# A change to a kernel

A Trainium2 kernel in raw Bass. Each change is traced through the code before it is run; then its result is given, and at the end why.

## The inputs

From the reference program:

~~~python
kernel_name = 'mk_seq_preln_d2_jaxref_r4_e1b466'
~~~

The reference program's inputs, by name, type and shape:

~~~text
L0_attn_x: float32 [1, 2048, 512]
L0_attn_W_xproj: float32 [96, 512]
L0_attn_W_dt: float32 [512, 64]
L0_attn_b_dt: float32 [512]
L0_attn_A_log: float32 [512, 16]
L0_attn_D_param: float32 [512]
L0_ffn_SU_ug: float32 [512]
L0_ffn_SU_dp: float32 [2048]
L0_ffn_Wscale_ug: float32 [4096]
L0_ffn_Wscale_dp: float32 [512]
L0_ffn_W_up: float32 [2048, 512]
L0_ffn_W_gate: float32 [2048, 512]
L0_ffn_W_down: float32 [512, 2048]
L1_attn_W_in: float32 [2048, 512]
L1_attn_conv_w: float32 [1024, 1024]
L1_attn_W_x: float32 [160, 1024]
L1_attn_W_dt: float32 [1024, 128]
L1_attn_b_dt: float32 [1024]
L1_attn_D: float32 [1024]
L1_attn_W_out: float32 [512, 1024]
L1_ffn_gate_w: float32 [64, 512]
L1_ffn_wg: float32 [64, 512, 192]
L1_ffn_wu: float32 [64, 512, 192]
L1_ffn_wd: float32 [64, 192, 512]
~~~

## The kernel

This version passes the check below. Parts that the changes do not touch are left out, as marked.

~~~python
import numpy as np
T, D = 2048, 512
P = 128
CH = 512
NCH = T // CH
TT = CH // P
KT = D // P
NS = 16
R = 64
F0 = 2048
M0 = F0 // P
HALF = M0 // 2
I1 = 1024
M1 = I1 // P
E, TOPK, CAP, FE = 64, 8, 128, 192
# ... lines 16 to 23 left out
HALVES = [(kind, c, part) for c in range(NCH) for kind, part in (("ffn", 0), ("ffn", 1), ("mixer", 0))]
# ... lines 25 to 32 left out
def build(nc, a):
# ... lines 34 to 40 left out
    sem = lambda n: top.enter_context(nc.semaphore(n))
    def wait(eng, s, v):
        if not (isinstance(v, int) and v <= 0):
            eng.wait_ge(s, v)
    def sb(ctx, name, shape, dt=fp32):
        return ctx.enter_context(nc.sbuf_tensor(name, shape, dt))
# ... lines 47 to 49 left out
    class Norm:
        def __init__(self, n, ctx):
# ... lines 52 to 57 left out
            self.xT = sem(n + "_xT")
            self.lo = sem(n + "_lo")
            self.st6 = sb(ctx, n + "_st6", [P, TT, 6])
# ... lines 61 to 66 stand in the diff
        ident = sb(small, "ident", [P, P])
        neghalf = sb(small, "neghalf", [P, TT])
        eps = sb(small, "eps", [P, TT])
        bank = [top.enter_context(nc.psum_tensor(f"bank{i}", [P, 512], fp32)) for i in range(8)]
        def norm_rstd(pool, n, c):
            pool.wait_ge(S_const, 1)
            pool.wait_ge(n.mv, c + 1)
# ... lines 74 to 82 stand in the diff
            xall = sb(A, "xall", [P, NCH, TT, D])
            wxp = sb(A, "wxp", [P, KT, P])
            wdt = sb(A, "wdt", [R, D])
# ... lines 86 to 93 left out
            cs = sb(A, "cs", [P, M2])
            state = sb(A, "state", [P, KT, NS])
            xnt = sb(A, "xnt", [P, 2, D])
# ... lines 97 to 102 stand in the diff
                raw_u = sb(prep_only, "raw_u", [P, 2, 4, 512])
                raw_d = sb(prep_only, "raw_d", [P, 2, M0 * P])
                wsdp = sb(prep_only, "wsdp", [P, D])
# ... lines 106 to 108 left out
            xn2T = sb(A, "xn2T", [P, 2, KT, CH], f32r)
# ... lines 110 to 116 left out
            xT = sb(A, "xT", [P, 2, KT, CH], f32r)
# ... lines 118 to 128 stand in the diff
            ones = sb(A, "ones", [P, P], bf16)
            chosen_sum = sb(A, "chosen_sum", [P, E], bf16)
            first_slot = sb(A, "first_slot", [P, E])
# ... lines 132 to 139 left out
            PB, PC, dA, PF = bank[0], bank[1], bank[2:4], bank[4:8]
            HB = bank[0:4]
# ... lines 142 to 144 left out
            S_bf = sem("butterfly"); S_sel = sem("selectors")
            S_su = [sem(f"up_stored{i}") for i in range(4)]; S_sd = [sem(f"down_stored{i}") for i in range(2)]
            S_wx = sem("winx_in"); S_cv = sem("conv_in"); S_pr = [sem("plain_in0"), sem("plain_in1")]
            S_fm = sem("fold_mm"); S_mh = sem("mixer_hi"); S_fl = sem("fold_lo"); S_wl = sem("plain_lo")
            S_ms = [sem("mixer_stored0"), sem("mixer_stored1")]
            S_ring = [sem(f"ring_in{i}") for i in range(RING)]; S_dk = sem("down_block_used")
# ... lines 151 to 157 stand in the diff
            S_g = sem("gate_mm"); S_up = sem("up_mm"); S_th = sem("tanh_done"); S_hg = sem("half_gated")
            S_gt = sem("gated"); S_ah = sem("gated_hi"); S_al = sem("gated_lo")
            S_dm = sem("down_mm"); S_de = sem("down_added"); S_x3 = sem("x3_stored")
# ... lines 161 to 164 left out
            HEAD = 5
            SPAN = 4 * NS
            state_at = lambda c, n, m: HEAD + SPAN * c + 4 * n + m
            DRAIN = HEAD + SPAN * NCH
# ... lines 169 to 182 left out
                spread(quanta[first:first + 2 * PER], range(state_at(c, 5, 0), state_at(c, 14, 1)))
# ... lines 184 to 211 stand in the diff
            LAST = route_at[-1] + 10
            def returned(what, c, i):
                if what == "yT":
                    return S_x1, TT * c + i + 1
                if what == "ffn_T":
                    return n2.lo, TT * c + i + 1
                if what == "mixer_T":
                    return n3.lo, TT * c + i + 1
                if what == "scan_T":
                    return n1.xT, TT * c + i + 1
                if what == "xdbl":
                    return S_h2, c + 1
                return S_rel, KT * c + i + 1
# ... lines 225 to 233 left out
            def tile_of(h, j):
                kind, _, part = HALVES[h]
# ... lines 236 to 239 left out
            def before_half(h):
                kind, c, part = HALVES[h]
# ... lines 242 to 244 left out
            with nc.Block() as block:
                @block.sync
                def _(sp):
# ... lines 248 to 254 left out
                    def load_raw(kind, g):
                        if kind == "d":
                            src = a["wdT"].rearrange("(m p) h -> p m h", p=P)[:, :, P * g:P * g + P]
                            sp.dma_start(rawd.rearrange("p (m h) -> p m h", m=M0), src).then_inc(S_rawd, 16)
                        else:
                            src = a["wgT" if g < 4 else "wuT"].rearrange("(k p) i -> p k i", p=P)[:, :, 512 * (g % 4):512 * (g % 4) + 512]
                            sp.dma_start(raw_u[:, g % 2], src).then_inc(S_raw[g % 2], 16)
                    def store_prep(i, m):
                        g = group_of[i]
                        sp.wait_ge(S_pl, 4 * i + m + 1)
                        if kinds[i] == "u":
                            for part in range(2):
                                dst = gate_up[g // 4, 4 * (g % 4):4 * (g % 4) + 4, :, m, part, :].rearrange("t p c -> p t c")
# ... lines 268 to 359 left out
                    for pos in range(LAST):
# ... lines 361 to 374 left out
                                fill_slots(4 * n, 4)
# ... lines 376 to 383 stand in the diff
                    sp.wait_ge(S_x3, 16 * NCH)
                    sp.wait_ge(S_fill, 16 * (2 + E // 4 + NCH))
                @block.tensor
                def _(pe):
                    def transposes(n, i, t, b, src):
                        pe.wait_ge(n.xn, i + 1)
                        for k in range(KT):
                            last = nc.tensor.transpose(b[:, k * P:(k + 1) * P], src[:, k * P:(k + 1) * P], ident[:, :])
                        last.then_inc(n.tp, 1)
# ... lines 393 to 396 left out
                    def quantum(h, kind, j):
                        kind_of_half, c, part = HALVES[h]
# ... lines 399 to 460 left out
                    def side(pos):
                        if pos in prep_at:
                            prep(*prep_at[pos])
                        if pos in fold_at:
                            fold(*fold_at[pos])
# ... lines 466 to 479 stand in the diff
                    def y_transposes(c, t, b):
                        pe.wait_ge(S_ya, NS * (c + 1))
                        for k in range(KT):
                            last = nc.tensor.transpose(b[:, k * P:(k + 1) * P], y[c % 2][:, k, t * P:(t + 1) * P], ident[:, :])
                        last.then_inc(S_yT, 1)
                    def xdbl(c, b):
                        pe.wait_ge(n1.xT, TT * c + TT)
                        for k in range(KT):
                            last = nc.tensor.matmul(b[:, :], wxp[:, k, :], y[c % 2][:, k, :], start=(k == 0), stop=(k == KT - 1))
                        last.then_inc(S_xd, 1)
# ... lines 490 to 515 stand in the diff
                        side(1)
                        xdbl(0, HB[0])
                        side(2)
                        for k in range(KT):
                            dt(0, k, HB[(k + 1) % 4])
                        side(3)
                        side(4)
                        pe.wait_ge(S_rel, TT)
# ... lines 524 to 546 stand in the diff
                        else:
                            pe.wait_ge(n4.xT, i)
                        transposes(n4, i, i % TT, HB[0], row[:, i % 2, 0:D])
# ... lines 550 to 590 left out
                def _(act):
# ... lines 592 to 616 left out
                    def side(pos):
# ... lines 618 to 631 left out
                    def evac(n, i, t, b, dst):
                        act.wait_ge(n.tp, i + 1)
                        nc.scalar.activation(dst[:, :, t * P:(t + 1) * P], b[:, :].rearrange("p (k q) -> p k q", k=KT),
                                             ACT.Copy).then_inc(n.xT, 1)
                    def split_x(c, b):
                        act.wait_ge(S_xd, c + 1)
                        nc.scalar.activation(dtr, b[0:R, :], ACT.Copy)
                        nc.scalar.activation(xdr[c % 2][:, :], b[:, :], ACT.Copy).then_inc(S_hi, 1)
                    def softplus_exp(c, k, b):
                        act.wait_ge(S_dt, KT * c + k + 1)
                        nc.scalar.activation(dl[c % 2][:, k, :], b[:, :], ACT.Abs, bias=b_dt[:, k:k + 1]).then_inc(S_abs, 1)
# ... lines 643 to 648 stand in the diff
                        nc.scalar.activation(dl[c % 2][:, :, :], dl[c % 2][:, :, :], ACT.Ln, bias=1.0).then_inc(S_ln, 1)
                    def y_init(c):
                        act.wait_ge(S_u, c + 1)
                        for k in range(KT):
                            last = nc.scalar.activation(y[c % 2][:, k, :], y[c % 2][:, k, :], ACT.Copy, scale=dpar[:, k:k + 1])
                        last.then_inc(S_yi, 1)
                    def decay(c, n, k):
                        i = KT * (NS * c + n) + k
# ... lines 657 to 679 stand in the diff
                        for k in range(KT):
                            softplus_exp(0, k, HB[(k + 1) % 4])
# ... lines 682 to 684 left out
                        y_init(0)
                        decay(0, 0, 0)
                        decay(0, 0, 1)
# ... lines 688 to 702 stand in the diff
                                decay(c, n + 1, 0)
                                decay(c, n + 1, 1)
                            elif c + 1 < NCH:
                                decay(c + 1, 0, 0)
# ... lines 707 to 712 stand in the diff
                    def route_T(i):
                        act.wait_ge(n4.tp, i + 1)
                        wait(act, S_lg, i)
                        nc.scalar.activation(x4T[:, :, :], HB[0][:, :].rearrange("p (k q) -> p k q", k=KT), ACT.Copy).then_inc(n4.xT, 1)
                    act.wait_ge(S_w, 16 * 10)
                    nc.scalar.activation(an[:, :, :], an[:, :, :], ACT.Exp).then_inc(S_an, 1)
# ... lines 719 to 729 stand in the diff
                        for c, t in mixer_T_in_drain:
                            if mixer_T_in_drain[c, t] == pos:
                                evac(n3, TT * c + t, t, HB[t], operand(half_of["mixer", c, 0])[:, 0])
# ... lines 733 to 739 left out
                def _(dve):
                    def stats(n, t, src):
                        nc.vector.bn_stats(n.st6[:, t, :], src[:, t, :]).then_inc(n.bn, 1)
                    def aggregate(n, c):
                        dve.wait_ge(S_const, 1)
                        dve.wait_ge(n.bn, TT * (c + 1))
# ... lines 746 to 756 stand in the diff
                        nc.vector.tensor_tensor(dst[:, 1, :, tok], b[:, :].rearrange("p (k q) -> p k q", k=KT),
                                                dst[:, 0, :, tok].bitcast(fp32), ALU.subtract).then_inc(n.lo, 1)
# ... lines 759 to 795 left out
                    def side(pos):
                        if pos - 1 in prep_at:
                            prep_lo(*prep_at[pos - 1])
                        if pos - 1 in fold_at:
                            fold_lo(*fold_at[pos - 1])
                        for h, kind, j in quanta_at.get(pos - 1, ()):
                            if kind == "up":
                                gated(h, j)
                            elif (kind, j) == ("down", HALF - 1):
                                down_added(h)
# ... lines 806 to 815 stand in the diff
                        nc.vector.tensor_tensor(u[:, :, :], dl[c % 2][:, :, :], y[c % 2][:, :, :], ALU.mult).then_inc(S_u, 1)
                    def x1_added(c, t, b):
                        dve.wait_ge(S_yT, TT * c + t + 1)
# ... lines 819 to 836 stand in the diff
                            stats(n3, t, xall[:, m])
                        aggregate(n3, m)
                    def scan_stats(c):
                        dve.wait_ge(S_x[c], 16)
                        for t in range(TT):
# ... lines 842 to 879 stand in the diff
                    def states(c):
                        for n in range(NS):
                            i = NS * c + n
                            dve.wait_ge(S_bb, i + 1)
                            wait(dve, S_sv, i)
                            wait(dve, S_cm, i)
# ... lines 886 to 892 stand in the diff
                            def scan(k):
                                dve.wait_ge(S_dA, KT * i + k + 1)
                                wait(dve, S_sv, NS * (c - 1) + n + 1)
                                nc.vector.tensor_tensor_scan(bx[:, k, :], dA[k % 2][:, :], bx[:, k, :], state[:, k, n:n + 1],
# ... lines 897 to 903 stand in the diff
                            scan(3)
                            side(state_at(c, n, 2))
                            norms(c, n, 2)
# ... lines 907 to 916 left out
                    def route(i, part):
# ... lines 918 to 920 left out
                        def after(s):
                            dve.wait_ge(S_const, 1)
                            dve.wait_ge(S_r, RS * i + s)
# ... lines 924 to 930 stand in the diff
                            nc.vector.reduce_max(rc[:, 0:1], HB[2][:, 0:E], AX.X).then_inc(S_r, 1)
                            after(1)
                            nc.vector.tensor_scalar(rc[:, 1:2], rc[:, 0:1], -1.0, None, ALU.mult).then_inc(S_r, 1)
# ... lines 934 to 950 left out
                        else:
# ... lines 952 to 964 left out
                            nc.vector.tensor_scalar(top8[:, 2, :], top8[:, 1, :], 0.0, FAR, ALU.is_equal, ALU.mult).then_inc(S_r, 1)
                            after(16)
                            nc.vector.scalar_tensor_tensor(out=idx[:, i % 2, :], in0=top8[:, 1, :], scalar=-1.0, in1=top8[:, 2, :],
# ... lines 968 to 973 stand in the diff
                    dve.wait_ge(S_an, 1)
                    nc.vector.tensor_scalar(an[:, :, :], an[:, :, :], -1.0, None, ALU.mult).then_inc(S_an, 1)
                    nc.vector.tensor_scalar(gsh[:, 0:M0], wsg, 0.5 / D ** 0.5, None, ALU.mult).then_inc(S_cs, 1)
# ... lines 977 to 980 left out
                    nc.vector.tensor_scalar(cs[:, 0:M0], cs[:, 0:M0], 0.5 / (D * F0 ** 0.5), None, ALU.mult).then_inc(S_cs, 1)
                    nc.vector.tensor_scalar(cs[:, M0:M2], cs[:, M0:M2], 0.5, None, ALU.mult).then_inc(S_cs, 1)
                    dve.wait_ge(S_st0, 1)
# ... lines 984 to 1001 stand in the diff
                        if pos == DRAIN + 4:
# ... lines 1003 to 1012 stand in the diff
# ... lines 1013 to 1027 left out
                def _(pool):
                    def add(c, n):
# ... lines 1030 to 1041 left out
                    def side(pos):
                        for h, kind, j in quanta_at.get(pos - 2, ()):
                            if kind == "up":
                                gated_lo(h, j)
                    def butterfly(g, part):
# ... lines 1047 to 1067 left out
                    def correction(c, k):
                        pool.wait_ge(S_rs, KT * c + k + 1)
                        pool.wait_ge(S_rel, KT * c + k + 1)
                        nc.gpsimd.tensor_tensor(spc[:, k % 2, :], dl[c % 2][:, k, :], spc[:, k % 2, :], ALU.subtract).then_inc(S_co, 1)
                        pool.wait_ge(S_co, KT * c + k + 1)
                        nc.gpsimd.tensor_tensor(spr[:, k, :], spr[:, k, :], spc[:, k % 2, :], ALU.add).then_inc(S_sp, 1)
                    def softplus_sum(c):
                        pool.wait_ge(S_ln, c + 1)
                        pool.wait_ge(S_sp, KT * (c + 1))
                        nc.gpsimd.tensor_tensor(dl[c % 2][:, :, :], dl[c % 2][:, :, :], spr[:, :, :], ALU.add).then_inc(S_dl, 1)
                    def states(c):
                        for n in range(NS):
                            for m in range(4):
# ... lines 1081 to 1083 left out
                                if c >= 1 and (n, m) == (2, 2):
                                    norm_rstd(pool, n2, c - 1)
# ... lines 1086 to 1101 stand in the diff
                        nc.gpsimd.indirect_dma_start(a["slots"][:, :], bass.IndirectOffsetOnAxis(idx[:, i % 2, k:k + 1], 0),
                                                     row[:, i % 2, :], None, bounds_check=E * P - 1, oob_is_err=False).then_inc(S_sct[i % 2], 16)
                    norm_rstd(pool, n1, 0)
# ... lines 1105 to 1113 stand in the diff
                        side(pos)
                        if pos == DRAIN + 5:
# ... lines 1116 to 1337 left out
~~~

## The check

Each version is built for the chip and then run in the instruction-level simulator with its race detector on. The run must end, and the outputs must be finite and agree with the reference within bounds. A version can fail by a data race, a semaphore race, a deadlock, NaN or inf, wrong values, a read of memory that it has not written, or a refusal by the build. The simulator fills memory that was never written with NaN and refuses most reads of bytes that still belong to an earlier tile.

## Change 1, to the kernel above

~~~diff
--- before.py
+++ after.py
@@ -61,6 +61,10 @@
             self.mvt = sb(ctx, n + "_mvt", [P, TT, 2])
             self.vet = sb(ctx, n + "_vet", [P, TT])
             self.rst = sb(ctx, n + "_rst", [P, TT])
+            self.ngt = sb(ctx, n + "_ngt", [P, TT])
+            self.nbt = sb(ctx, n + "_nbt", [P, TT])
+            self.ng = sem(n + "_ng")
+            self.nb = sem(n + "_nb")
     with top:
         S_const = sem("constants_ready")
         small = top.enter_context(ExitStack())
@@ -74,9 +78,9 @@
             nc.gpsimd.tensor_tensor(n.vet[:, :], n.mvt[:, :, 1], eps[:, :], ALU.add).then_inc(n.ve, 1)
             pool.wait_ge(n.ve, c + 1)
             nc.gpsimd.tensor_tensor(n.rst[:, :], n.vet[:, :], neghalf[:, :], ALU.pow).then_inc(n.rs, 1)
-        def normalize(n, t, dst, src):
-            return nc.vector.tensor_scalar(dst, src[:, t, :], n.mvt[:, t, 0:1], n.rst[:, t:t + 1],
-                                           ALU.subtract, ALU.mult).then_inc(n.xn, 1)
+            pool.wait_ge(n.rs, c + 1)
+            pool.wait_ge(n.ng, c + 1)
+            nc.gpsimd.tensor_tensor(n.nbt[:, :], n.ngt[:, :], n.rst[:, :], ALU.mult).then_inc(n.nb, 1)
         A = ExitStack()
         with A:
             n1, n2, n3, n4 = (Norm(n, A) for n in ("n1", "n2", "n3", "n4"))
@@ -97,6 +101,8 @@
             dtr = xnt[0:R, 0, :]
             xdr = [sb(A, f"xdr{i}", [P, CH], f32r) for i in range(2)]
             th = sb(A, "th", [P, 2, CH])
+            one = sb(A, "one", [P, 1])
+            minus_one = sb(A, "minus_one", [P, 1])
             with ExitStack() as prep_only:
                 staged_u = sb(prep_only, "staged_u", [P, 2, 4, 512], f32r)
                 staged_d = sb(prep_only, "staged_d", [P, 2, 2, 512], f32r)
@@ -118,11 +124,11 @@
             y = [sb(A, f"y{i}", [P, KT, CH]) for i in range(2)]
             dl = [sb(A, f"dl{i}", [P, KT, CH]) for i in range(2)]
             u = sb(A, "u", [P, KT, CH])
-            bx = sb(A, "bx", [P, KT, CH])
-            hc = sb(A, "hc", [P, KT, CH])
-            with ExitStack() as softplus_only:
-                spr = sb(softplus_only, "spr", [P, KT, CH])
-                spc = sb(softplus_only, "spc", [P, 2, CH])
+            spr = sb(A, "spr", [P, KT, CH])
+            spc = sb(A, "spc", [P, 2, CH])
+            with ExitStack() as scan_only:
+                bx = sb(scan_only, "bx", [P, KT, CH])
+                hc = sb(scan_only, "hc", [P, KT, CH])
             gate = sb(A, "gate", [P, KT, E])
             before_f = sb(A, "before_f", [P, P])
             before = sb(A, "before", [P, P], bf16)
@@ -151,7 +157,7 @@
             S_an = sem("decay_rates"); S_cs = sem("scales_ready"); S_st0 = sem("state_zeroed")
             S_xd = sem("xdbl_mm"); S_hi = sem("xdbl_hi"); S_h2 = sem("xdbl_split"); S_dt = sem("dt_mm")
             S_abs = sem("sp_abs"); S_exp = sem("sp_exp"); S_ln = sem("sp_ln"); S_rel = sem("sp_relu")
-            S_sp = sem("sp_corrected"); S_rs = sem("sp_rounded"); S_co = sem("sp_rest"); S_dl = sem("delta_ready"); S_u = sem("u_ready"); S_yi = sem("y_init")
+            S_sp = sem("sp_corrected"); S_ro = sem("sp_one_added"); S_rs = sem("sp_rounded"); S_co = sem("sp_rest"); S_dl = sem("delta_ready"); S_u = sem("u_ready"); S_yi = sem("y_init")
             S_bb = sem("b_bcast"); S_cb = sem("c_bcast"); S_dA = sem("dA_ready"); S_bm = sem("bx_made")
             S_sc = sem("scanned"); S_sv = sem("state_saved"); S_cm = sem("h_weighted"); S_ya = sem("y_added")
             S_yT = sem("y_transposed"); S_x1 = sem("x1_made")
@@ -184,28 +190,29 @@
             spread(quanta[-4 * PER:-PER], range(DRAIN + 2, DRAIN + 2 + 3 * PER))
             spread(quanta[-PER:], range(DRAIN + 6 + 3 * PER, DRAIN + 6 + 4 * PER))
             END = DRAIN + 6 + 4 * PER
-            kinds = ["u", "u", "d"] * 4
+            kinds = [w for w in "duuuduuuduud"]
             group_of = [kinds[:i].count(kinds[i]) for i in range(len(kinds))]
             prep_places = list(range(1, HEAD)) + [state_at(0, n, m) for n in range(11) for m in range(4)]
             prep_at = {place: (i // 4, i % 4) for i, place in enumerate(prep_places)}
             fold_at = {state_at(0, 12 + m, 1): (0, m) for m in range(KT)} | {state_at(1, 1 + m, 1): (1, m) for m in range(KT)}
             FOLDS, PLAINS = 2 * KT, 2 * M1
             plain_at = {state_at(1, 5, 1) + 3 * i // 2: i for i in range(PLAINS)}
-            borrow_at = {}
+            borrowed_b, borrowed_c = {}, {}
             for c in range(NCH):
                 for t in range(TT):
+                    bank_of = borrowed_b if t % 2 else borrowed_c
                     if c >= 1:
-                        borrow_at[state_at(c, 1 + t // 2, t % 2)] = ("yT", c - 1, t)
-                        borrow_at[state_at(c, 3 + t // 2, t % 2)] = ("ffn_T", c - 1, t)
+                        bank_of[c, 1 + t // 2] = ("yT", c - 1, t)
+                        bank_of[c, 3 + t // 2] = ("ffn_T", c - 1, t)
                         if t < 2:
-                            borrow_at[state_at(c, 15, t)] = ("mixer_T", c - 1, t)
+                            bank_of[c, 15] = ("mixer_T", c - 1, t)
                     if c >= 2 and t >= 2:
-                        borrow_at[state_at(c, 0, t - 2)] = ("mixer_T", c - 2, t)
+                        bank_of[c, 0] = ("mixer_T", c - 2, t)
                     if c + 1 < NCH:
-                        borrow_at[state_at(c, 5 + t // 2, t % 2)] = ("scan_T", c + 1, t)
-                        borrow_at[state_at(c, 9 + t, 0)] = ("dt", c + 1, t)
+                        bank_of[c, 5 + t // 2] = ("scan_T", c + 1, t)
+                        bank_of[c, 9 + t // 2] = ("dt", c + 1, t)
                 if c + 1 < NCH:
-                    borrow_at[state_at(c, 7, 0)] = ("xdbl", c + 1, 0)
+                    borrowed_c[c, 7] = ("xdbl", c + 1, 0)
             mixer_T_in_drain = {(2, 2): DRAIN, (2, 3): DRAIN + 1, (3, 0): DRAIN + 4 + 3 * PER, (3, 1): DRAIN + 4 + 3 * PER,
                                 (3, 2): DRAIN + 5 + 3 * PER, (3, 3): DRAIN + 5 + 3 * PER}
             route_at = [DRAIN + 12 + 5 * i for i in range(12)] + [END + 1 + 3 * i for i in range(4)]
@@ -376,8 +383,8 @@
                         if pos == state_at(3, 0, 0):
                             for c in range(NCH):
                                 zero_rows(c)
-                        if pos == state_at(3, 8, 0):
-                            sp.wait_ge(S_u, NCH)
+                        if pos == DRAIN + 4:
+                            sp.wait_ge(S_ya, NS * NCH)
                             for dst, src in ((gate[:, :, :], a["gateT"].rearrange("(k p) e -> p k e", p=P)), (before_f[:, :], a["before"]),
                                              (first_slot[:, :], a["first_slot"]), (number[:, :], a["number"])):
                                 sp.dma_start(dst, src).then_inc(S_sm, 16)
@@ -466,14 +473,16 @@
                         for q in quanta_at.get(pos, ()):
                             quantum(*q)
                     def bcast_b(c, n):
+                        if n and (c, n - 1) in borrowed_b:
+                            pe.wait_ge(*returned(*borrowed_b[c, n - 1]))
+                        if n == 0 and (c - 1, NS - 1) in borrowed_b:
+                            pe.wait_ge(*returned(*borrowed_b[c - 1, NS - 1]))
                         wait(pe, S_bm, NS * c + n)
                         nc.tensor.matmul(PB[:, :], sel[:, n:n + 1].to_broadcast([P, P]), xdr[c % 2][:, :],
                                          start=True, stop=True).then_inc(S_bb, 1)
                     def bcast_c(c, n):
-                        for m in (1, 0):
-                            if state_at(c, n, m) in borrow_at:
-                                pe.wait_ge(*returned(*borrow_at[state_at(c, n, m)]))
-                                break
+                        if (c, n) in borrowed_c:
+                            pe.wait_ge(*returned(*borrowed_c[c, n]))
                         wait(pe, S_cm, NS * c + n)
                         nc.tensor.matmul(PC[:, :], sel[:, NS + n:NS + n + 1].to_broadcast([P, P]), xdr[c % 2][:, :],
                                          start=True, stop=True).then_inc(S_cb, 1)
@@ -490,26 +499,27 @@
                     def dt(c, k, b):
                         pe.wait_ge(S_h2, c + 1)
                         nc.tensor.matmul(b[:, :], wdt[:, k * P:(k + 1) * P], dtr, start=True, stop=True).then_inc(S_dt, 1)
-                    def borrowed(c, n, m):
-                        if state_at(c, n, m) not in borrow_at:
-                            return
-                        what, b, i = borrow_at[state_at(c, n, m)]
-                        if m and state_at(c, n, 0) in borrow_at:
-                            pe.wait_ge(*returned(*borrow_at[state_at(c, n, 0)]))
-                        else:
-                            wait(pe, S_cm, NS * c + n)
-                        if what == "yT":
-                            y_transposes(b, i, PC)
-                        elif what == "ffn_T":
-                            transposes(n2, TT * b + i, i, PC, xnt[:, i % 2, :])
-                        elif what == "mixer_T":
-                            transposes(n3, TT * b + i, i, PC, xnt[:, i % 2, :])
-                        elif what == "scan_T":
-                            transposes(n1, TT * b + i, i, PC, xnt[:, i % 2, :])
-                        elif what == "xdbl":
-                            xdbl(b, PC)
-                        else:
-                            dt(b, i, PC)
+                    def borrowed(c, n):
+                        for b, lent in ((PC, borrowed_c), (PB, borrowed_b)):
+                            if (c, n) not in lent:
+                                continue
+                            what, of, i = lent[c, n]
+                            if b is PC:
+                                wait(pe, S_cm, NS * c + n)
+                            else:
+                                pe.wait_ge(S_bm, NS * c + n + 1)
+                            if what == "yT":
+                                y_transposes(of, i, b)
+                            elif what == "ffn_T":
+                                transposes(n2, TT * of + i, i, b, xnt[:, i % 2, :])
+                            elif what == "mixer_T":
+                                transposes(n3, TT * of + i, i, b, spr[:, i, :])
+                            elif what == "scan_T":
+                                transposes(n1, TT * of + i, i, b, xnt[:, i % 2, :])
+                            elif what == "xdbl":
+                                xdbl(of, b)
+                            else:
+                                dt(of, i, b)
                     def first_head():
                         for t in range(TT):
                             transposes(n1, t, t, HB[t], xnt[:, t % 2, :])
@@ -524,23 +534,25 @@
                         bcast_b(0, 0)
                     def states(c):
                         for n in range(NS):
-                            borrowed(c, n, 0)
                             side(state_at(c, n, 0))
-                            borrowed(c, n, 1)
+                            borrowed(c, n)
+                            if (c, n) not in borrowed_c:
+                                bcast_c(c, n)
                             side(state_at(c, n, 1))
-                            bcast_c(c, n)
+                            side(state_at(c, n, 2))
+                            if (c, n) in borrowed_c:
+                                bcast_c(c, n)
                             if n + 1 < NS:
                                 bcast_b(c, n + 1)
                             elif c + 1 < NCH:
                                 bcast_b(c + 1, 0)
-                            side(state_at(c, n, 2))
                             side(state_at(c, n, 3))
                     def mixer_T(c, t):
                         if c == 2:
                             pe.wait_ge(S_cm, NS * NCH)
                         else:
                             pe.wait_ge(S_r, RS * 3 * TT)
-                        transposes(n3, TT * c + t, t, HB[t], xnt[:, t % 2, :])
+                        transposes(n3, TT * c + t, t, HB[t], spr[:, t, :])
                     def route_T(i):
                         if i == 0:
                             pe.wait_ge(n2.lo, TT * NCH)
@@ -643,6 +655,12 @@
                         nc.scalar.activation(spr[:, k, :], b[:, :], ACT.Relu, bias=b_dt[:, k:k + 1]).then_inc(S_rel, 1)
                         act.wait_ge(S_abs, KT * c + k + 1)
                         nc.scalar.activation(dl[c % 2][:, k, :], dl[c % 2][:, k, :], ACT.Exp, scale=-1.0).then_inc(S_exp, 1)
+                    def rounded_sum(c, k):
+                        act.wait_ge(S_exp, KT * c + k + 1)
+                        wait(act, S_sp, KT * c + k - 1)
+                        nc.scalar.activation(spc[:, k % 2, :], dl[c % 2][:, k, :], ACT.Identity, bias=one[:, 0:1]).then_inc(S_ro, 1)
+                        act.wait_ge(S_ro, KT * (c - 1) + k + 1)
+                        nc.scalar.activation(spc[:, k % 2, :], spc[:, k % 2, :], ACT.Identity, bias=minus_one[:, 0:1]).then_inc(S_rs, 1)
                     def softplus_ln(c):
                         act.wait_ge(S_exp, KT * (c + 1))
                         act.wait_ge(S_sp, KT * (c + 1))
@@ -657,23 +675,46 @@
                         act.wait_ge(S_dl, c + 1)
                         wait(act, S_sc, i - 1)
                         nc.scalar.activation(dA[k % 2][:, :], dl[c % 2][:, k, :], ACT.Exp, scale=an[:, k, n:n + 1]).then_inc(S_dA, 1)
-                    def borrowed(pos):
-                        if pos not in borrow_at:
-                            return
-                        what, c, i = borrow_at[pos]
-                        if what == "ffn_T":
-                            evac(n2, TT * c + i, i, PC, xn2T[:, 0])
-                        elif what == "mixer_T":
-                            evac(n3, TT * c + i, i, PC, xT[:, 0])
-                        elif what == "scan_T":
-                            evac(n1, TT * c + i, i, PC, y[c % 2])
-                        elif what == "xdbl":
-                            split_x(c, PC)
-                        elif what == "dt":
-                            softplus_exp(c, i, PC)
+                    def borrowed(c, n):
+                        for b, lent in ((PC, borrowed_c), (PB, borrowed_b)):
+                            if (c, n) not in lent:
+                                continue
+                            what, of, i = lent[c, n]
+                            if what == "ffn_T":
+                                evac(n2, TT * of + i, i, b, xn2T[:, 0])
+                            elif what == "mixer_T":
+                                evac(n3, TT * of + i, i, b, xT[:, 0])
+                            elif what == "scan_T":
+                                evac(n1, TT * of + i, i, b, y[of % 2])
+                            elif what == "xdbl":
+                                split_x(of, b)
+                            elif what == "dt":
+                                softplus_exp(of, i, b)
+                    def normed(n, c, t, dst):
+                        act.wait_ge(n.nb, c + 1)
+                        nc.scalar.activation(dst, xall[:, c, t, :], ACT.Identity, bias=n.nbt[:, t:t + 1],
+                                             scale=n.rst[:, t:t + 1]).then_inc(n.xn, 1)
+                    def norms(c, n, m):
+                        if c >= 1:
+                            if (n, m) in ((2, 3), (3, 2)):
+                                for t in ((0, 1) if n == 2 else (2, 3)):
+                                    wait(act, n2.tp, TT * (c - 1) + t - 1 if n == 3 else 0)
+                                    normed(n2, c - 1, t, xnt[:, t % 2, :])
+                            if (n, m) == (14, 3):
+                                for t in range(TT):
+                                    normed(n3, c - 1, t, spr[:, t, :])
+                        if c + 1 < NCH and (n, m) in ((4, 3), (5, 2)):
+                            for t in ((0, 1) if n == 4 else (2, 3)):
+                                wait(act, n2.tp, TT * c)
+                                wait(act, n1.tp, TT * (c + 1) + t - 1 if n == 5 else 0)
+                                normed(n1, c + 1, t, xnt[:, t % 2, :])
                     def first_head():
                         for t in range(TT):
-                            evac(n1, t, t, HB[t], y[0])
+                            wait(act, n1.tp, t - 1)
+                            normed(n1, 0, t, xnt[:, t % 2, :])
+                            if t >= 1:
+                                evac(n1, t - 1, t - 1, HB[t - 1], y[0])
+                        evac(n1, TT - 1, TT - 1, HB[TT - 1], y[0])
                         side(1)
                         split_x(0, HB[0])
                         side(2)
@@ -688,15 +729,20 @@
                     def states(c):
                         for n in range(NS):
                             i = NS * c + n
-                            borrowed(state_at(c, n, 0))
                             side(state_at(c, n, 0))
                             decay(c, n, 2)
                             decay(c, n, 3)
-                            borrowed(state_at(c, n, 1))
+                            norms(c, n, 0)
+                            borrowed(c, n)
                             side(state_at(c, n, 1))
-                            if n == 13 and c + 1 < NCH:
+                            norms(c, n, 1)
+                            if n in (9, 10) and c + 1 < NCH:
+                                rounded_sum(c + 1, 2 * n - 18)
+                                rounded_sum(c + 1, 2 * n - 17)
+                            if n == 12 and c + 1 < NCH:
                                 softplus_ln(c + 1)
                             side(state_at(c, n, 2))
+                            norms(c, n, 2)
                             act.wait_ge(S_sc, KT * (i + 1))
                             nc.scalar.activation(state[:, :, n:n + 1], bx[:, :, CH - 1:CH], ACT.Copy).then_inc(S_sv, 1)
                             if n + 1 < NS:
@@ -707,6 +753,7 @@
                                 decay(c + 1, 0, 1)
                                 y_init(c + 1)
                             side(state_at(c, n, 3))
+                            norms(c, n, 3)
                     def route_exp(i):
                         act.wait_ge(S_r, RS * i + 2)
                         nc.scalar.activation(rt[:, 0, :], HB[2][:, 0:E], ACT.Exp, bias=rc[:, 1:2], accum_out=rc[:, 2:3]).then_inc(S_ex, 1)
@@ -719,11 +766,19 @@
                     nc.scalar.activation(sel[:, :], self32[:, :], ACT.Copy).then_inc(S_sel, 1)
                     act.wait_ge(S_an, 2)
                     act.wait_ge(S_cs, 5)
+                    act.wait_ge(S_const, 1)
                     first_head()
                     for c in range(NCH):
                         states(c)
                     for pos in range(DRAIN, LAST):
                         side(pos)
+                        if pos in (DRAIN + 6, DRAIN + 8):
+                            for t in range(pos - DRAIN - 6, pos - DRAIN - 4):
+                                wait(act, n2.tp, TT * (NCH - 1) + t - 1 if t >= 2 else 0)
+                                normed(n2, NCH - 1, t, xnt[:, t % 2, :])
+                        if pos == mixer_T_in_drain[3, 0] - 1:
+                            for t in range(TT):
+                                normed(n3, NCH - 1, t, spr[:, t, :])
                         if pos in (DRAIN + 7, DRAIN + 9):
                             for t in range(pos - DRAIN - 7, pos - DRAIN - 5):
                                 evac(n2, TT * (NCH - 1) + t, t, HB[t], xn2T[:, 0])
@@ -746,11 +801,8 @@
                         for t in range(TT):
                             last = nc.vector.bn_aggr(n.mvt[:, t, :], n.st6[:, t, :])
                         last.then_inc(n.mv, 1)
-                    def normed(n, c, t, src):
-                        dve.wait_ge(n.rs, c + 1)
-                        if t >= 2:
-                            dve.wait_ge(n.tp, TT * c + t - 1)
-                        normalize(n, t, xnt[:, t % 2, :], src)
+                        dve.wait_ge(n.mv, c + 1)
+                        nc.vector.tensor_scalar(n.ngt[:, :], n.mvt[:, :, 0], -1.0, None, ALU.mult).then_inc(n.ng, 1)
                     def split_lo(n, i, t, b, dst):
                         dve.wait_ge(n.xT, i + 1)
                         tok = slice(t * P, (t + 1) * P)
@@ -806,10 +858,19 @@
                     def split_x_lo(c, b):
                         dve.wait_ge(S_hi, c + 1)
                         nc.vector.tensor_tensor(xdr[c % 2][96:P, :], b[96:P, :], xdr[c % 2][96:P, :].bitcast(fp32), ALU.subtract).then_inc(S_h2, 1)
-                    def rounded_sum(c, k):
-                        dve.wait_ge(S_exp, KT * c + k + 1)
-                        wait(dve, S_sp, KT * c + k - 1)
-                        nc.vector.tensor_scalar(spc[:, k % 2, :], dl[c % 2][:, k, :], 1.0, 1.0, ALU.add, ALU.subtract).then_inc(S_rs, 1)
+                    def first_softplus():
+                        for k in range(KT):
+                            dve.wait_ge(S_exp, k + 1)
+                            dve.wait_ge(S_rel, k + 1)
+                            wait(dve, S_sp, k - 1)
+                            nc.vector.tensor_scalar(spc[:, k % 2, :], dl[0][:, k, :], 1.0, 1.0, ALU.add, ALU.subtract).then_inc(S_rs, 1)
+                            dve.wait_ge(S_rs, k + 1)
+                            nc.vector.tensor_tensor(spc[:, k % 2, :], dl[0][:, k, :], spc[:, k % 2, :], ALU.subtract).then_inc(S_co, 1)
+                            dve.wait_ge(S_co, k + 1)
+                            nc.vector.tensor_tensor(spr[:, k, :], spr[:, k, :], spc[:, k % 2, :], ALU.add).then_inc(S_sp, 1)
+                        dve.wait_ge(S_ln, 1)
+                        dve.wait_ge(S_sp, KT)
+                        nc.vector.tensor_tensor(dl[0][:, :, :], dl[0][:, :, :], spr[:, :, :], ALU.add).then_inc(S_dl, 1)
                     def delta_x(c):
                         dve.wait_ge(S_dl, c + 1)
                         dve.wait_ge(n1.xT, TT * (c + 1))
@@ -819,18 +880,19 @@
                         nc.vector.tensor_tensor(xall[:, c, t, :], xall[:, c, t, :], b[:, :], ALU.add).then_inc(S_x1, 1)
                         dve.wait_ge(S_x1, TT * c + t + 1)
                         stats(n2, t, xall[:, c])
-                    def borrowed(pos):
-                        if pos not in borrow_at:
-                            return
-                        what, c, i = borrow_at[pos]
-                        if what == "yT":
-                            x1_added(c, i, PC)
-                        elif what == "ffn_T":
-                            split_lo(n2, TT * c + i, i, PC, xn2T)
-                        elif what == "mixer_T":
-                            split_lo(n3, TT * c + i, i, PC, xT)
-                        elif what == "xdbl":
-                            split_x_lo(c, PC)
+                    def borrowed(c, n):
+                        for b, lent in ((PC, borrowed_c), (PB, borrowed_b)):
+                            if (c, n) not in lent:
+                                continue
+                            what, of, i = lent[c, n]
+                            if what == "yT":
+                                x1_added(of, i, b)
+                            elif what == "ffn_T":
+                                split_lo(n2, TT * of + i, i, b, xn2T)
+                            elif what == "mixer_T":
+                                split_lo(n3, TT * of + i, i, b, xT)
+                            elif what == "xdbl":
+                                split_x_lo(of, b)
                     def mixer_stats(m):
                         dve.wait_ge(S_de, TT * (half_of["ffn", m, 1] + 1))
                         for t in range(TT):
@@ -842,38 +904,18 @@
                             stats(n1, t, xall[:, c])
                         aggregate(n1, c)
                     def norms(c, n, m):
-                        if c >= 1:
-                            if (n, m) == (2, 1):
-                                aggregate(n2, c - 1)
-                            if (n, m) in ((2, 3), (3, 2)):
-                                for t in ((0, 1) if n == 2 else (2, 3)):
-                                    wait(dve, n3.tp, TT * (c - 1))
-                                    normed(n2, c - 1, t, xall[:, c - 1])
-                            if (n, m) == (14, 1):
-                                mixer_stats(c - 1)
-                            if n + 1 == NS and m >= 2 or (n, m) == (14, 3):
-                                for t in ((0, 1) if n == 14 else (m,)):
-                                    dve.wait_ge(S_dt, KT * min(c + 2, NCH))
-                                    dve.wait_ge(n2.tp, TT * c)
-                                    normed(n3, c - 1, t, xall[:, c - 1])
-                        if c + 1 < NCH:
-                            if (n, m) == (3, 3):
-                                scan_stats(c + 1)
-                            if (n, m) in ((4, 3), (5, 2)):
-                                for t in ((0, 1) if n == 4 else (2, 3)):
-                                    wait(dve, n2.tp, TT * c)
-                                    normed(n1, c + 1, t, xall[:, c + 1])
-                            if 9 <= n < 9 + KT and m == 2:
-                                rounded_sum(c + 1, n - 9)
+                        if c >= 1 and (n, m) == (2, 1):
+                            aggregate(n2, c - 1)
+                        if c >= 1 and (n, m) == (14, 1):
+                            mixer_stats(c - 1)
+                        if c + 1 < NCH and (n, m) == (3, 3):
+                            scan_stats(c + 1)
                     def first_head():
                         scan_stats(0)
-                        for t in range(TT):
-                            normed(n1, 0, t, xall[:, 0])
                         side(1)
                         split_x_lo(0, HB[0])
                         side(2)
-                        for k in range(KT):
-                            rounded_sum(0, k)
+                        first_softplus()
                         side(3)
                         side(4)
                         delta_x(0)
@@ -886,7 +928,6 @@
                             dve.wait_ge(S_u, c + 1)
                             nc.vector.tensor_tensor(bx[:, :, :], u[:, :, :], PB[:, :].unsqueeze(1).to_broadcast([P, KT, CH]),
                                                     ALU.mult).then_inc(S_bm, 1)
-                            borrowed(state_at(c, n, 0))
                             side(state_at(c, n, 0))
                             norms(c, n, 0)
                             dve.wait_ge(S_bm, i + 1)
@@ -897,7 +938,7 @@
                                                              ALU.mult, ALU.add).then_inc(S_sc, 1)
                             scan(0)
                             scan(1)
-                            borrowed(state_at(c, n, 1))
+                            borrowed(c, n)
                             side(state_at(c, n, 1))
                             norms(c, n, 1)
                             scan(2)
@@ -924,7 +965,8 @@
                         if part == 0:
                             wait(dve, S_sct[i % 2], 16 * TOPK * (i // 2))
                             dve.wait_ge(n4.rs, i + 1)
-                            normalize(n4, t, r[:, 0:D], xall[:, c])
+                            nc.vector.tensor_scalar(r[:, 0:D], xall[:, c, t, :], n4.mvt[:, t, 0:1], n4.rst[:, t:t + 1],
+                                                    ALU.subtract, ALU.mult).then_inc(n4.xn, 1)
                         elif part == 1:
                             nc.vector.tensor_copy(r[:, ROW - 1:ROW], number[:, :])
                             dve.wait_ge(S_lg, i + 1)
@@ -968,6 +1010,8 @@
                                                            op0=ALU.add, op1=ALU.add).then_inc(S_r, 1)
                     nc.vector.memset(state[:, :, :], 0.0).then_inc(S_st0, 1)
                     nc.vector.memset(eps[:, :], EPS)
+                    nc.vector.memset(one[:, :], 1.0)
+                    nc.vector.memset(minus_one[:, :], -1.0)
                     nc.vector.memset(gsh[:, M0:M2], 0.5)
                     nc.vector.memset(neghalf[:, :], -0.5).then_inc(S_const, 1)
                     dve.wait_ge(S_w, 16 * 10)
@@ -984,18 +1028,16 @@
                     first_head()
                     for c in range(NCH):
                         states(c)
-                    dve.wait_ge(S_sm, 16 * 4)
-                    nc.vector.memset(ones[:, :], 1.0)
-                    nc.vector.memset(chosen_sum[:, :], 0.0)
-                    nc.vector.tensor_copy(before[:, :], before_f[:, :]).then_inc(S_bt, 1)
                     for pos in range(DRAIN, LAST):
                         side(pos)
+                        if pos == DRAIN + 11:
+                            dve.wait_ge(S_sm, 16 * 4)
+                            nc.vector.memset(ones[:, :], 1.0)
+                            nc.vector.memset(chosen_sum[:, :], 0.0)
+                            nc.vector.tensor_copy(before[:, :], before_f[:, :]).then_inc(S_bt, 1)
                         for c, t in mixer_T_in_drain:
                             if c == 3 and mixer_T_in_drain[c, t] == pos + 2 and t == 0:
                                 mixer_stats(c)
-                            if c == 3 and mixer_T_in_drain[c, t] == pos + 1:
-                                dve.wait_ge(n2.tp, TT * NCH)
-                                normed(n3, c, t, xall[:, c])
                             if mixer_T_in_drain[c, t] == pos:
                                 split_lo(n3, TT * c + t, t, HB[t], operand(half_of["mixer", c, 0]))
                         c = NCH - 1
@@ -1003,10 +1045,6 @@
                             for t in range(TT):
                                 x1_added(c, t, HB[t])
                             aggregate(n2, c)
-                        if pos in (DRAIN + 6, DRAIN + 8):
-                            for t in range(pos - DRAIN - 6, pos - DRAIN - 4):
-                                dve.wait_ge(n3.tp, TT * c)
-                                normed(n2, c, t, xall[:, c])
                         if pos in (DRAIN + 7, DRAIN + 9):
                             for t in range(pos - DRAIN - 7, pos - DRAIN - 5):
                                 split_lo(n2, TT * c + t, t, HB[t], xn2T)
@@ -1086,16 +1124,19 @@
                                 if c >= 1 and (n, m) == (14, 2):
                                     norm_rstd(pool, n3, c - 1)
                                 if c + 1 < NCH:
-                                    if (n, m) == (4, 2):
+                                    if (n, m) == (4, 1):
                                         norm_rstd(pool, n1, c + 1)
-                                    if 9 <= n < 9 + KT and m == 3:
-                                        correction(c + 1, n - 9)
-                                    if (n, m) == (13, 3):
+                                    if n in (9, 10) and m == 3:
+                                        correction(c + 1, 2 * n - 18)
+                                        correction(c + 1, 2 * n - 17)
+                                    if (n, m) == (13, 1):
                                         softplus_sum(c + 1)
+                                if c == 0 and (n, m) in butterflies:
+                                    for part in butterflies[n, m]:
+                                        butterfly(1 + n // 4, part)
                             add(c, n)
-                            if c == 0:
-                                for part in {2: (0,), 0: (1, 2), 1: ()}[n % 3] if 2 <= n < 10 else ():
-                                    butterfly((n + 1) // 3, part)
+                    butterflies = {(0, 1): (0,), (1, 1): (1,), (2, 1): (2,), (4, 1): (0,), (5, 1): (1,), (6, 1): (2,),
+                                   (8, 1): (0, 1), (9, 1): (2,)}
                     def rows_out(i, k):
                         if k == 0:
                             pool.wait_ge(S_r, RS * (i + 1))
@@ -1105,9 +1146,6 @@
                     pool.wait_ge(S_w, 16 * 10)
                     for part in range(3):
                         butterfly(0, part)
-                    for k in range(KT):
-                        correction(0, k)
-                    softplus_sum(0)
                     for c in range(NCH):
                         states(c)
                     for pos in range(DRAIN, LAST):
~~~

### Trace

1. Hunks in order.
 - `Norm` gains `ngt`, `nbt` ([P,4] each) and semaphores `ng`, `nb`.
 - `norm_rstd` adds a Pool multiply into `nbt`; the DVE `normalize` goes.
 - `one` and `minus_one` are added.
 - `spr`/`spc` become permanent; `bx`/`hc` now share space with `gate` and what follows it.
 - `S_ro` is added; `kinds` is reordered; `borrow_at` becomes `borrowed_b` (PB) and `borrowed_c` (PC).
 - The gate DMA moves to DRAIN+4 behind `S_ya`.
 - PE: `bcast_b`, `bcast_c`, `borrowed`, `states` order; mixer transposes read `spr`.
 - ACT: `rounded_sum`, `normed`, `norms`, `borrowed`, drain calls.
 - DVE: `aggregate` makes `ngt`; `first_softplus`; norms removed; `ones`/`before` move to DRAIN+11.
 - Pool: new positions for `norm_rstd`, `correction`, `softplus_sum`, `butterfly`.

2. Norm arithmetic. ACT computes `rst*x + nbt` with `nbt = -mean*rst`, the same value as before. Chain: `bn_aggr` -> `mv` -> `ngt`/`ng` on DVE; Pool waits `mv`, `ve`, `rs`, `ng`, then raises `nb`; ACT waits `nb >= c+1`. All are SBUF operands, legal on Pool and ACT. Can DVE rewrite `mvt`/`ngt` while Pool or ACT still reads the old values? The n2 aggregate for chunk c-1 sits at (2,1) of chunk c; before it DVE ran `split_lo` of the previous n2 chunk, which waits `xT`, hence transposes, hence `normed`, hence `nb`. n1 closes through its xT wait, n3 through `split_lo` at (c,0).

3. n4: does anything wait on an `ng` nobody raises? `route` waits `n4.rs >= i+1`, 16 counts, so its rate is per tile, while `norm_rstd` computes all four columns per call. The n4 producers are in left-out lines; no finding rests on them.

4. `xnt` reuse. n2 at (2,3) waits only 0. Earlier readers of `xnt` are the n1 transposes (ACT waited `n1.tp` in `evac`) and `dt` reading `dtr` (ACT waited `S_dt` in `softplus_exp`). Both waits precede on the same queue. n2 at (3,2), c=1: t=2 waits `n2.tp >= 1`, t=3 waits 2; PE does t=0 in PC and t=1 in PB at (1,3), before ACT's (3,2). n1 at (4,3) waits `n2.tp >= 4c`, supplied by (c,4). n1 at (5,2), t=2 waits `4(c+1)+1`. `split_x` at n=7 follows the evacuation of all four n1 tiles. Closed.

5. PB loan. PE waits `S_bm >= NS*c+n+1`, so DVE has finished reading the broadcast. `bcast_b(c,n+1)` waits `returned(borrowed_b[c,n])`; at the chunk edge `(c-1, 15)` is checked. Example c=1, n=3: `("ffn_T",0,1)` returns at `n2.lo >= 2`; PC's t=0 returns at 1. ACT and DVE iterate PC then PB, so counts rise in tile order. For `dt`, `S_rel` follows the Abs on the same queue, so both bank reads are finished. The last loan is (3,15), mixer tile (2,1): does the drain overwrite bank 0 early? `y_transposes(3,...)` waits `S_ya >= 64`; the add of n=15 needs DVE's weighting, issued after `split_lo` in the middle of that state. VectorE is strict FIFO, as the Trainium skill's tensor-engine page states. No bank conflict appears.

6. PC loan: PE waits `S_cm >= NS*c+n`, then `bcast_c` waits for the return. With a loan, `bcast_c` now comes after `side(2)`. Can `side(2)` need work DVE does after waiting for the C broadcast? DVE handles position pos-1 in `side(pos)` and runs its own `side(state_at(c,n,2))` first in the printed order. No cycle is visible.

7. Softplus counts. c=0: `first_softplus` raises `S_rs`, `S_co`, `S_sp` four times each on DVE. For c=1, ACT waits `S_ro >= KT*0+k+1`, matching that `S_ro` starts with chunk 1. k=0 waits `S_sp >= 3`, already met; k=2 at n=10 waits 5, raised by Pool's correction of k=0 at (9,3). Pool's (9,3) waits `S_rs >= 5,6`, raised by ACT at (9,1). `softplus_ln` at n=12 needs `S_sp` 8, from (10,3). `softplus_sum` at (13,1) follows it. The DVE and Pool increments are separated by `S_dl` and by every later state, so no wait is ambiguous. In the head, DVE waits `S_ln` before `side(3)`; whether ACT reaches `softplus_ln(0)` first is in the three left-out ACT lines.

8. `spr` as mixer staging. ACT writes it at (14,3); does `softplus_sum` still read it? `n3.nb` is raised by Pool at (14,2), after the sum at (13,1). The Trainium skill's GPSIMD page says consecutive Pool instructions are no barrier between cores, but each core takes its shares in turn and completion needs all eight, so `nb` complete implies the sum is complete. Tiles 2 and 3 are transposed at (c+1,0); ACT's `evac` there precedes the Relu at n=9. In the drain, n3 of chunk 3 is written after the evacuations at DRAIN and DRAIN+1. Closed.

9. `bx`/`hc` under `gate`. Previously the overlap was with `spr`/`spc`, hence `S_u`. The DMA now waits `S_ya >= 64`, so scans, weighting and adds are finished. ACT's last state copy reads `bx[:, :, 511]` and is not implied by `S_ya`. If `gate` starts at `bx`'s start, the element for k=0 lies at bytes 2044-2047; `gate` fills 0-1023, `before_f` 1024-1535, `before` to 1791, `ones` to 2047, `chosen_sum` to 2175, `first_slot` to 2431. The DMA destinations seen miss 2044. `ones` covers it, but DVE's memset at DRAIN+11 follows drain `split_lo` waits on later ACT work. `number`'s offset is not printed; a hit at 4092, 6140 or 8188 is possible but not shown.

10. `kinds`: "duuuduuuduud" has 8 u and 4 d. The d entries are at 0, 4, 8, 11, so they run in the head and at states 3, 7, 10. Butterfly 1 is at n=0..2, 2 at 4..6, 3 at 8..9, each before its use. `butterflies` is assigned before `states` is called. `store_prep` indexes by `kinds` and `group_of`; the raw-load order is left out.

11. Fresh names: `one` and `minus_one` are memset before `S_const`, and ACT waits `S_const`. Space: permanent 12 KiB plus the larger of 16 KiB and the gate group; small growth, total not formable.

12. Weighing: every printed wait has a matching increment, and every moved buffer has a chain. The riskiest new access is the gate DMA over `bx`, closed by `S_ya` for the scan work and by offsets for the last state copy. What remains lies in left-out lines: head order, raw loads, `number`. The forecast is a pass.

Verdict before the run: it passes the check (chance of passing: 69 in 100).

### Result

The version passed the check.

## Why change 1 passed

A near version read memory that it had not written, or went out of bounds:

~~~text
RuntimeError: Attempt to read data for sbuf tensor before_f (id: 73) accessed memory that's potentially conflicting with
  - spr (line 46, 
~~~

From that version to this one:

~~~diff
--- before.py
+++ after.py
@@ -125,9 +125,9 @@
             dl = [sb(A, f"dl{i}", [P, KT, CH]) for i in range(2)]
             u = sb(A, "u", [P, KT, CH])
-            bx = sb(A, "bx", [P, KT, CH])
-            hc = sb(A, "hc", [P, KT, CH])
-            with ExitStack() as softplus_only:
-                spr = sb(softplus_only, "spr", [P, KT, CH])
-                spc = sb(softplus_only, "spc", [P, 2, CH])
+            spr = sb(A, "spr", [P, KT, CH])
+            spc = sb(A, "spc", [P, 2, CH])
+            with ExitStack() as scan_only:
+                bx = sb(scan_only, "bx", [P, KT, CH])
+                hc = sb(scan_only, "hc", [P, KT, CH])
             gate = sb(A, "gate", [P, KT, E])
             before_f = sb(A, "before_f", [P, P])
@@ -384,6 +384,6 @@
                             for c in range(NCH):
                                 zero_rows(c)
-                        if pos == state_at(3, 8, 0):
-                            sp.wait_ge(S_u, NCH)
+                        if pos == DRAIN + 4:
+                            sp.wait_ge(S_ya, NS * NCH)
                             for dst, src in ((gate[:, :, :], a["gateT"].rearrange("(k p) e -> p k e", p=P)), (before_f[:, :], a["before"]),
                                              (first_slot[:, :], a["first_slot"]), (number[:, :], a["number"])):
@@ -1029,10 +1029,11 @@
                     for c in range(NCH):
                         states(c)
-                    dve.wait_ge(S_sm, 16 * 4)
-                    nc.vector.memset(ones[:, :], 1.0)
-                    nc.vector.memset(chosen_sum[:, :], 0.0)
-                    nc.vector.tensor_copy(before[:, :], before_f[:, :]).then_inc(S_bt, 1)
                     for pos in range(DRAIN, LAST):
                         side(pos)
+                        if pos == DRAIN + 11:
+                            dve.wait_ge(S_sm, 16 * 4)
+                            nc.vector.memset(ones[:, :], 1.0)
+                            nc.vector.memset(chosen_sum[:, :], 0.0)
+                            nc.vector.tensor_copy(before[:, :], before_f[:, :]).then_inc(S_bt, 1)
                         for c, t in mixer_T_in_drain:
                             if c == 3 and mixer_T_in_drain[c, t] == pos + 2 and t == 0:
~~~

The change gives `spr` a second job: ACT's `normed(n3, c - 1, t, spr[:, t, :])` at (14,3) and in the drain, with PE transposing from it. So `spr` is live long after the last softplus. Two things keep that right: `spr` is allocated in `A` itself, outside the inner scope, and only `bx` and `hc` share bytes with `gate` and its neighbours. The load moves to `DRAIN + 4` behind `sp.wait_ge(S_ya, NS * NCH)`, so the scans, the weighting and the adds are done with `bx` and `hc`; ACT's last state copy of `bx` is not behind that wait (step 9).

The near version kept `spr` in `softplus_only`, with the load at `state_at(3, 8, 0)` behind only `S_u`. If `gate` starts where `spr` does, `gate` fills bytes 0-1023 and `before_f` 1024-1535, inside tile 0 of `spr` (0-2047). ACT writes that tile at (3,14). DVE's later `tensor_copy(before[:, :], before_f[:, :])` is then the refused read; the message names `before_f` and `spr`, and the ACT write is likely the other side.

The deciding rule, the simulator refuses most reads of bytes that still belong to another tile, is the check's and the message's. Before the change `spr` served only the softplus there, so `S_u` sufficed. The chip is not run.

The trace in hindsight. The forecast was right. Steps 8 and 9 decided it: the first follows `spr` as staging, the second checks `bx` under the gate group behind `S_ya`. The trace never asked whether the late `spr` writes would have hit `before_f` had `spr` stayed in the shared scope; step 9 only says the overlap was formerly with `spr`/`spc`. The pass settles for the simulator the doubts left open: the n4 producers in step 3, the head order of `softplus_ln` in step 7, the offset of `number` in step 9 and the raw-load order in step 10. All four rested on left-out lines.

To carry over. When a scratch buffer gets a second, later use, check every tensor that shares its bytes and move the scope, the load and the wait that guards the load together.
